# A change to a kernel

A Trainium2 kernel in raw Bass. Each change is traced through the code before it is run; then its result is given, and at the end why.

## The inputs

The reference program's inputs, by name, type and shape:

~~~text
L0_attn_a_hidden_states: float32 [2, 1024, 128]
L0_attn_a_norm_w: float32 [128]
L0_attn_a_W_in: float32 [128, 512]
L0_attn_a_conv_w: float32 [256, 1, 4]
L0_attn_a_W_x: float32 [256, 96]
L0_attn_a_W_dt: float32 [64, 256]
L0_attn_a_b_dt: float32 [256]
L0_attn_a_A_log: float32 [256, 16]
L0_attn_a_D_param: float32 [256]
L0_attn_a_W_out: float32 [256, 128]
L0_attn_b_W_query: float32 [128, 128]
L0_attn_b_W_key: float32 [128, 128]
L0_attn_b_W_value: float32 [128, 128]
L0_ffn_W1: float32 [128, 512]
L0_ffn_b1: float32 [512]
L0_ffn_quantum_phases: float32 [512]
L0_ffn_quantum_weights_real: float32 [512]
L0_ffn_quantum_weights_imag: float32 [512]
L0_ffn_W2: float32 [512, 128]
L0_ffn_b2: float32 [128]
~~~

## The kernel

This version passes the check below. Parts that the changes do not touch are left out, as marked.

~~~python
from contextlib import ExitStack
import numpy as np
import concourse.bass as bass
from concourse import mybir
ALU = mybir.AluOpType
ACT = mybir.ActivationFunctionType
AX_X = mybir.AxisListType.X
F32 = mybir.dt.float32
BF16 = mybir.dt.bfloat16
P = 128
BATCH, SEQ, D = 2, 1024, 128
TILES = SEQ // P
E, NST, RANK, KCONV = 256, 16, 64, 4
EH = E // P
F = 512
FC = F // P
CH = 512
NCH = SEQ // CH
TPC = CH // P
B_ROWS, C_ROWS, LOW_ROWS = (0, 64, 96), 32, 96
SLOTS = 4
STEPS = NST * EH
NPT = 4
# ... lines 24 to 28 left out
TENTH_TURN = float(np.float32(0.1 / TWO_PI))
# ... lines 30 to 34 left out
DA, BB, YY, SIDE = 0, 2, 3, 5
# ... lines 36 to 41 left out
ALONE = (
    [("x_in", 0)] + convolved(0, 0) + [("taps", 0), ("x_out", 0, 1), ("x_out", 0, 0), ("softplus_tables", 0)]
    + [("norm_rest", 0), ("xdb", 0), ("xdb_out", 0), ("dt", 0, 0), ("dt", 0, 1), ("softplus", 0)]
    + [("b3_high", 0), ("b3_rest", 0), ("b3_mid", 0), ("b3_low", 0), ("du", 0), ("turn", 1)]
)
BESIDE = [
# ... lines 48 to 56 left out
    [("softplus", 1), ("norm", 1, 5), ("turn", 3), ("b3_rest", 1), ("x", 2, 0, 0)],
    [("du", 1), ("turned", 3), ("b3_mid", 1), ("b3_sub", 1), ("x", 2, 0, 1)],
    [("b3_low", 1), ("x_out", 2, 0), ("x", 2, 1, 0)],
# ... lines 60 to 63 left out
    [("x", 3, 1, 0), ("w_folded", 0)],
    [("x1", 1, 6)],
    [("x_out", 3, 1), ("silu", 2)],
    [],
    [("xdb", 2)],
    [("xdb_out", 2), ("xdb", 3)],
# ... lines 70 to 82 stand in the diff
GROUPS = [h for h in HALVES if h[0] != "norm3"]
# ... lines 84 to 90 stand in the diff
    return KEY.index(m - after) if m - after in KEY else None
MIDWAY = {17: [("x", 3, 1, 1)], 24: [("dt", 3, 1)]}
NORM_PARTS = 3
for _p in range(NORM_PARTS):
    BESIDE[24].append(("half_norm", 0, _p))
def side_use(step):
    name, k = step[:2]
    if name == "half_turn":
        return [("half", k, 1)]
    if name in ("turn", "xdb", "w_turn", "w_fold") or name == "b3_rest" and k:
# ... lines 101 to 103 left out
    if name in ("z", "dt") or name == "x" and step[3] == 0:
        return [(f"{name}{step[2]}", k, 1)]
# ... lines 106 to 114 left out
FIRST, DONE = {}, {}
FIXED = {("half", 4): SIDE + 2, ("half", 10): DA}
POOL_STATES = tuple(range(NPT - 1, NST, 2))
B_FIRST = 2
BANK, BEFORE = [], []
# ... lines 120 to 125 left out
    DONE[_s, _b] = len(BANK)
def build(nc, hidden, norm_w, w_in, conv_w, w_x, w_dt, b_dt, a_log, d_param, w_out,
          w_q, w_k, w_v, w1, b1, phases, q_real, q_imag, w2, b2, out):
    with ExitStack() as ctx:
        def sb(name, shape, dt=F32):
            return ctx.enter_context(nc.sbuf_tensor(name, shape, dt))
        def sem(name):
            return ctx.enter_context(nc.semaphore(name))
# ... lines 134 to 147 left out
        a_sb = sb("a_sb", [P, EH, NST])
# ... lines 149 to 176 left out
        zs = sb("zs", [P, BATCH, EH, SEQ])
        delta = sb("delta", [P, BATCH, EH, SEQ])
        du = sb("du", [P, BATCH, EH, SEQ])
        xdb = sb("xdb", [P, SEQ])
        ebuf = sb("ebuf", [P, SEQ])
        sbuf_ = sb("sbuf_", [P, EH, SEQ])
        s2buf = sb("s2buf", [P, EH, SEQ])
        c_all = sb("c_all", [P, NST, CH])
        dbu = sb("dbu", [P, SLOTS, CH])
        hs = sb("hs", [P, SLOTS, CH])
        b_rows = sb("b_rows", [P, len(POOL_STATES), CH])
        prod = sb("prod", [P, SLOTS, CH])
        state = sb("state", [P, STEPS])
        y2 = sb("y2", [P, EH, CH])
# ... lines 191 to 193 left out
        convw_sb = hs[:, 0:E * KCONV // CH, :].rearrange("p s t -> p (s t)")
        b3_rest = y2[:, EH - 1, :]
# ... lines 196 to 199 left out
        def as_slots(t):
            return t.rearrange("p h (s t) -> p (h s) t", t=CH)
        wqk_sb = sbuf_[:, 0, 0:2 * D].rearrange("p (j d) -> p j d", d=D)
        wqkT_sb = sbuf_[:, 0, 2 * D:4 * D].rearrange("p (j d) -> p j d", d=D)
        turn, whole = as_slots(sbuf_[:, :, :]), as_slots(s2buf[:, :, :])
        part = whole
# ... lines 206 to 211 stand in the diff
        bc_dram = nc.dram_tensor("bc_scratch", [BATCH, 2 * NST, SEQ], F32, kind="Internal").ap()
        ps = ctx.enter_context(nc.psum_tensor("ps", [P, 8, CH], F32))
        x_loaded = [sem(f"x_loaded{b}") for b in range(BATCH)]
        mamba_w_loaded = sem("mamba_w_loaded")
        x_rest_loaded = sem("x_rest_loaded")
# ... lines 217 to 237 left out
        side_filled = sem("side_filled")
        side_copied = sem("side_copied")
# ... lines 240 to 252 left out
        b3_ready = sem("b3_ready")
        b2_split = sem("b2_split")
        b3_less_mid = sem("b3_less_mid")
        xn_scales = sem("xn_scales")
        du_ready = sem("du_ready")
# ... lines 258 to 263 stand in the diff
        b_rest_loaded = sem("b_rest_loaded")
        pool_dbu_ready = sem("pool_dbu_ready")
        h_ready = sem("h_ready")
        prod_ready = sem("prod_ready")
        y_added = sem("y_added")
        y2_ready = sem("y2_ready")
# ... lines 270 to 277 left out
        out_read = sem("out_read")
# ... lines 279 to 289 left out
        class Chain:
            def __init__(self, eng, s):
                self.eng, self.s, self.n = eng, s, 0
            def add(self, ins):
# ... lines 294 to 297 left out
            def link(self, ins):
                self.add(ins)
                self.wait()
        def is0(v):
            return isinstance(v, int) and v == 0
        x_dram = hidden.rearrange("b (t p) d -> b p t d", p=P)
        out_dram = out.rearrange("b (t p) d -> b p t d", p=P)
        def x_of(b):
            return x_tok[:, b * TILES:(b + 1) * TILES, :]
        def half_of(b, h):
            return x_of(b)[:, h * HT:(h + 1) * HT, :]
        def flat(ap):
# ... lines 310 to 315 stand in the diff
            return (side_copied, DONE["b3_rest", k]) if k else (b3_ready, 1)
        def xT_of(b):
            return xnT[:, b, KCONV - 1:]
        def col(J):
            return slice(J % TILES, J % TILES + 1)
        def turned_out(i):
            last = max([-1] + [j for j in range(i) if HALVES[j][2] == HALVES[i][2]])
            return DONE["half", last] if last >= 0 else DONE["turn", NCH + HALVES[i][2]]
# ... lines 324 to 331 left out
        def _(sp):
            sp.dma_start(half_of(0, 0), x_dram[0][:, 0:HT, :]).then_inc(x_loaded[0], 16)
            sp.dma_start(theta[:, :], phases.rearrange("(p c) -> p c", c=FC)).then_inc(theta_loaded, 16)
            sp.dma_start(normw_sb[:, :], norm_w.rearrange("(p o) -> p o", o=1)).then_inc(win_loaded, 16)
            sp.dma_start(win_sb[:, :], w_in).then_inc(win_loaded, 16)
            sp.dma_start(convw_sb, conv_w.rearrange("e o k -> (e o k)").partition_broadcast(P)).then_inc(conv_w_loaded, 16)
            sp.dma_start(wx_sb[:, :, :], w_x.rearrange("(p c) r -> p c r", c=EH)).then_inc(wx_loaded, 16)
            sp.dma_start(a_sb[:, :, :], a_log.rearrange("(p c) n -> p c n", c=EH)).then_inc(small_w_loaded, 16)
            sp.dma_start(bdt_sb[:, :], b_dt.rearrange("(p c) -> p c", c=EH)).then_inc(small_w_loaded, 16)
            sp.dma_start(dpar_sb[:, :], d_param.rearrange("(p c) -> p c", c=EH)).then_inc(small_w_loaded, 16)
            sp.dma_start(taps[:, :, :], conv_w.rearrange("(p c) o k -> p c (o k)", c=EH)).then_inc(taps_loaded, 16)
            sp.dma_start(half_of(0, 1), x_dram[0][:, HT:, :]).then_inc(x_rest_loaded, 16)
            sp.wait_ge(wdt_cleared, 1)
            for j in range(RANK // NST):
                sp.dma_start(wdt_sb[32 * j + NST:32 * (j + 1), :], w_dt[j * NST:(j + 1) * NST, :]).then_inc(mamba_w_loaded, 16)
            sp.dma_start(wout_sb[:, :, :], w_out.rearrange("(p c) d -> p c d", c=EH)).then_inc(mamba_w_loaded, 16)
            sp.dma_start(x_of(1), x_dram[1]).then_inc(x_loaded[1], 16)
            for dst, src in ((b1_sb, b1), (wr_sb, q_real), (wi_sb, q_imag)):
                sp.dma_start(dst[:, :], src.rearrange("(p c) -> p c", c=FC)).then_inc(late_w_loaded, 16)
            sp.dma_start(b2_sb[:, :], b2.partition_broadcast(P)).then_inc(late_w_loaded, 16)
            sp.dma_start(w1_sb[:, :], w1).then_inc(late_w_loaded, 16)
            sp.dma_start(w2_sb[:, :, :], w2.rearrange("(p c) d -> p c d", c=FC)).then_inc(late_w_loaded, 16)
            for dst, src in ((wqk_sb[:, 0, :], w_q), (wqk_sb[:, 1, :], w_k), (wv_sb[:, :], w_v)):
                sp.dma_start(dst, src).then_inc(late_w_loaded, 16)
            for q in range(BATCH * NCH):
                b, c = q // NCH, q % NCH
                sp.wait_ge(side_copied, DONE["xdb", q])
# ... lines 359 to 364 stand in the diff
                            sp.wait_ge(pool_dbu_ready, len(POOL_STATES) * q)
                        src = bc_dram[b, NPT - 1:NPT + 2 * B_FIRST - 2:2, c * CH:(c + 1) * CH].partition_broadcast(P)
                        sp.dma_start(b_rows[:, 0:B_FIRST, :], src).then_inc(b_loaded, 16)
                    if g == (NST // 2 - 1 if q else 2):
                        src = bc_dram[b, NPT - 1 + 2 * B_FIRST:NST:2, c * CH:(c + 1) * CH].partition_broadcast(P)
                        sp.dma_start(b_rows[:, B_FIRST:, :], src).then_inc(b_rest_loaded, 16)
                    if q:
                        sp.wait_ge(prod_ready, STEPS * (q - 1) + 4 * (g + 1))
                    src = bc_dram[b, NST + 2 * g:NST + 2 * g + 2, c * CH:(c + 1) * CH].partition_broadcast(P)
                    sp.dma_start(c_all[:, 2 * g:2 * g + 2, :], src).then_inc(c_loaded, 16)
                    sp.wait_ge(c_loaded, 16 * (q * NST // 2 + g + 1))
            finals = [g for g in GROUPS if g[0] == "norm4"]
            for i, (_, b, h) in enumerate(finals):
                sp.wait_ge(x_final, i + 1)
                sp.dma_start(out_dram[b][:, h * HT:(h + 1) * HT, :], half_of(b, h)).then_inc(stored, 16)
            sp.wait_ge(stored, 16 * len(finals))
        @block.gpsimd
        def _(pool):
# ... lines 383 to 395 left out
            g.tensor_tensor(sel[:, :], selected(B_ROWS[0]), selected(B_ROWS[1]), ALU.add).then_inc(sel_made, 1)
            pool.wait_ge(sel_made, 1)
            g.tensor_tensor(sel[:, :], sel[:, :], selected(B_ROWS[2]), ALU.add).then_inc(sel_made, 1)
# ... lines 399 to 401 left out
            def root(n):
                if n < ROOTS_FIRST:
                    lo, hi = ((0, HT), (HT, TILES), (0, TILES), (0, TILES), (0, TILES))[n]
                    src, dst = (var_ln, rstd) if n in (2, 4) else (var_eps, rstd2)
                else:
                    h = HALVES[n - ROOTS_FIRST][2]
                    lo, hi, src, dst = h * HT, (h + 1) * HT, var_eps, rstd
                pool.wait_ge(var_ready, n + 1)
                g.tensor_tensor(dst[:, lo:hi], src[:, lo:hi], minus_half[:, lo:hi], ALU.pow).then_inc(root_ready, 1)
# ... lines 411 to 431 left out
            def products(q, i, r):
                k = i * (2 * NPT) + (q * STEPS + 2 * r)
                c_row = flat(c_all[:, bass.ds(i * NPT + r, 1), :])
                for h in range(EH):
                    if h == 0 and r % 2 == 0:
                        pool.wait_ge(c_loaded, i * 32 + (16 * (q * NST // 2 + r // 2 + 1)))
                    pool.wait_ge(h_ready, k + (h + 1))
                    if not (q == 0 and is0(i) and r < 2):
                        pool.wait_ge(y_added, k + (h + 1 - SLOTS))
                    if not isinstance(i, int):
                        pool.nop(nofuse=True)
                    sl = (2 * r + h) % SLOTS
                    g.tensor_tensor(prod[:, sl, :], hs[:, sl, :], c_row, ALU.mult).then_inc(prod_ready, 1)
                if i * NPT + r + 2 in POOL_STATES:
                    b, c = q // NCH, q % NCH
                    row = POOL_STATES.index(i * NPT + r + 2)
                    pool.wait_ge(b_loaded if row < B_FIRST else b_rest_loaded, 16 * (q + 1))
                    pool.wait_ge(du_ready, q + 1)
                    g.tensor_tensor(dbu[:, SLOTS - 1, :], b_rows[:, row, :], du[:, b, 1, c * CH:(c + 1) * CH], ALU.mult)\
                        .then_inc(pool_dbu_ready, 1)
            def step(name, k, *args):
                if name == "root":
                    root(k)
                elif name == "split_b2":
                    split_b2()
                elif name == "half_norm" and args[0] == NORM_PARTS - 1:
                    normalise(k)
                elif name == "du" and k >= NCH:
                    delta_u(k)
# ... lines 461 to 468 left out
            def delta_u(k):
                b = k // NCH
                pool.wait_ge(side_copied, DONE["dt1", k])
                g.tensor_tensor(du[:, b, :, cols(k)], delta[:, b, :, cols(k)], u[:, b, :, cols(k)], ALU.mult).then_inc(du_ready, 1)
            def beside(n):
                for st in BESIDE[n]:
                    step(*st)
            for q in range(NCH):
# ... lines 477 to 486 stand in the diff
                if m == 23:
                    normalise(4)
                elif m == 28:
                    normalise(5)
            root(ROOTS_FIRST + 6)
# ... lines 492 to 497 left out
        def _(act):
# ... lines 499 to 506 left out
            def copy_out(use, dsts, bias=None, func=None, uses=1, first=0):
                for t, dst in enumerate(dsts):
                    w = FIRST[use] + first + t
                    act.wait_ge(side_filled, w + 1)
                    src = ps[:, BANK[w], :]
                    if func is not None and bias is None:
                        s.activation(dst, src, func).then_inc(side_copied, 1)
                    elif func is not None:
                        s.activation(dst, src, func, bias=bias).then_inc(side_copied, 1)
                    else:
                        s.copy(dst, src).then_inc(side_copied, uses)
            def halves(ap):
                return [ap[:, t * CH:(t + 1) * CH] for t in range(2)]
# ... lines 520 to 524 left out
            def step(name, k, *args):
                b = k // NCH
                if name == "w_turned":
                    w = FIRST["w_turn", k]
                    act.wait_ge(side_filled, w + 1)
                    s.copy(flat(wqkT_sb[:, :, :]), ps[:, BANK[w], 0:2 * D]).then_inc(side_copied, 1)
                elif name == "w_folded":
                    w = FIRST["w_fold", k]
                    act.wait_ge(side_filled, w + 1)
                    s.activation(wm_sb[:, :], ps[:, BANK[w], 0:D], ACT.Identity, scale=QK).then_inc(side_copied, 1)
                elif name == "turned":
# ... lines 536 to 541 stand in the diff
                        act.wait_ge(convolved_alone, KCONV)
                        s.activation(u[:, b, h, cols(k)], u[:, b, h, cols(k)], ACT.Silu).then_inc(side_copied, 1)
                        return
                    copy_out((f"{name[0]}{h}", k), [(u if name == "x_out" else zs)[:, b, h, cols(k)]], func=ACT.Silu if (name, k) == ("x_out", 0) else None)
                elif name == "silu":
                    act.wait_ge(side_copied, DONE["x1", 1 if k == 1 else k + 1])
                    silu_sin_tables()
                    if k == 1:
                        s.activation(u[:, b, :, cols(k)], u[:, b, :, cols(k)], ACT.Silu).then_inc(u_ready, 1)
                        act.wait_ge(side_copied, DONE["z1", 0])
                        s.activation(zs[:, b, :, cols(0)], zs[:, b, :, cols(0)], ACT.Silu).then_inc(z_ready, 1)
# ... lines 553 to 562 left out
                elif name == "softplus":
                    if k:
                        softplus_tables()
                    for kk in range(k, k + 1 if k < NCH else k + NCH):
                        for h in range(EH):
                            copy_out((f"dt{h}", kk), [delta[:, b, h, cols(kk)]], bias=bdt_sb[:, h:h + 1], func=ACT.Softplus)
                    exp_tables()
                elif name == "b3_high" and k:
                    act.wait_ge(side_copied, DONE["xdb", k])
                    act.wait_ge(b3_rest_ready, 1)
                    s.copy(b3[:, b, cols(k)], b3_full(k)).then_inc(b3_high, 1)
                elif name == "b3_mid" and k:
                    w = FIRST["b3_rest", k]
                    act.wait_ge(side_filled, w + 1)
                    s.copy(b3[B_ROWS[1]:, b, cols(k)], ps[B_ROWS[1]:, BANK[w], :]).then_inc(b3_mid_ready, 1)
                elif name == "b3_low" and k:
                    act.wait_ge(b3_less_mid, k)
                    s.copy(b3[LOW_ROWS:, b, cols(k)], ps[LOW_ROWS:, BANK[FIRST["b3_rest", k]], :]).then_inc(side_copied, 1)
                elif name == "xn":
                    lo, hi = args
                    act.wait_ge(xn_scales, 1)
                    for t in range(lo, hi):
                        ins = s.activation(xn[:, t, :], x_of(k)[:, t, :], ACT.Identity, scale=rstd2[:, t:t + 1], bias=minus_mean_rstd2[:, t:t + 1])
                    if hi % HT == 0:
                        ins.then_inc(xn_ready, 1)
                elif name == "x1":
# ... lines 589 to 591 left out
                    for t in range(lo, lo + 2):
                        ins = s.activation(x_of(k)[:, t, :], x_of(k)[:, t, :], ACT.Identity, scale=one_rstd[:, t:t + 1],
# ... lines 594 to 596 left out
            def beside(n):
                for st in BESIDE[n]:
                    step(*st)
            def decays(q, i, r):
                b, c = q // NCH, q % NCH
                k = i * (2 * NPT) + (q * STEPS + 2 * r)
                for h in range(EH):
# ... lines 604 to 613 stand in the diff
                    chain.add(s.copy(state[:, j:j + 1], hs[:, j % SLOTS, CH - 1:CH]))
            def mamba_out(q):
                copy_out(("out", q), [y2[:, 0, :]])
            def ffn(groups, aside):
                units = [FC * g_ + f for g_ in groups for f in range(FC)]
                late = {0: (1, 4), 2: (1,), 6: (1, 2)}[groups[0]]
                def turns(U):
                    act.wait_ge(hid_in_psum, U + 1)
                    s.activation(turn[:, U % SLOTS, :], ps[:, UP[(U - units[0]) % 3], :], ACT.Identity, bias=b1_turns[:, U % FC:U % FC + 1],
                                 scale=TENTH_TURN).then_inc(turns_ready, 1)
# ... lines 624 to 626 left out
                def sine(U):
                    act.wait_ge(part_ready, U + 1)
                    s.activation(sn[:, U % SLOTS, :], part[:, U % SLOTS, :], ACT.Sin, scale=-2 * PI_LO).then_inc(sin_ready, 1)
# ... lines 630 to 650 left out
            def pT_copy(J, par, low, high, reuse):
# ... lines 652 to 655 left out
                s.copy(flat(pT_b[:, 0:4, :]), ps[:, low, :]).then_inc(pT_low, 1)
                if high is not None:
                    act.wait_ge(pT_in_psum, J * 2 + 2)
                    s.copy(flat(pT_b[:, 4:8, :]), ps[:, high, :]).then_inc(pT_high, 1)
            exp_tables()
            for st in TURN_FIRST:
                step(*st)
            act.wait_ge(small_w_loaded, 16 * N_SMALL)
            s.activation(a_sb[:, :, :], a_sb[:, :, :], ACT.Exp).then_inc(a_exp, 1)
# ... lines 665 to 667 left out
            for st in ALONE:
                step(*st)
            act.wait_ge(a_ready, 1)
            for q in range(NCH):
                act.wait_ge(du_ready, q + 1)
                for n in range(NST):
                    decays(q, n // NPT, n % NPT)
# ... lines 675 to 677 left out
                        mamba_out(q - 1)
                    beside(NST * q + n)
            def aside(n):
                if n == 1:
                    act.wait_ge(side_copied, DONE["z1", 1])
# ... lines 683 to 710 stand in the diff
                    probabilities(J, 0, SIDE, 1 if J else 0)
                J = key_tile_at(m, 3)
                if J is not None:
                    pT_copy(J, 0, SIDE, SIDE + 1, 1 if J else 0)
                if m == 28:
# ... lines 716 to 757 left out
        def _(dve):
# ... lines 759 to 762 left out
            def variance(lo, hi):
                chain.wait()
                v_.tensor_scalar(var_eps[:, lo:hi], mv[:, lo:hi, 1], LN_EPS, None, ALU.add).then_inc(var_ready, 1)
            def twice_normed(lo, hi):
                chain.wait()
                v_.tensor_scalar(var_eps[:, lo:hi], mv[:, lo:hi, 1], 1.0 + RMS_EPS, RMS_EPS * LN_EPS, ALU.mult, ALU.add).then_inc(var_ready, 1)
            def normed_once():
                v_.tensor_scalar(var_ln[:, :], mv[:, :, 1], LN_EPS, None, ALU.add).then_inc(var_ready, 1)
# ... lines 771 to 799 left out
            def norm_step(b, p):
# ... lines 801 to 805 left out
                elif p == 5:
# ... lines 807 to 810 left out
                    v_.scalar_tensor_tensor(minus_mean_rstd[:, :], mv[:, :, 0], -1.0, rstd[:, :], ALU.mult, ALU.mult).then_inc(x1_scales, 1)
                elif p == 4:
                    root_known(3)
                    v_.scalar_tensor_tensor(minus_mean_rstd2[:, :], mv[:, :, 0], -1.0, rstd2[:, :], ALU.mult, ALU.mult).then_inc(xn_scales, 1)
            def step(name, k, *args):
                b = k // NCH
                if name == "norm":
                    norm_step(k, *args)
                elif name == "taps":
                    taps_alone()
                elif name == "norm_rest":
                    norm_rest()
                elif name == "coef":
                    coefficients()
                elif name == "half_norm":
                    half_norm(k, args)
                elif name == "b3_high" and k == 0:
                    dve.wait_ge(side_copied, DONE["xdb", k])
                    v_.tensor_copy(b3[:, b, cols(k)], b3_full(k)).then_inc(b3_high, 1)
                elif name == "b3_mid" and k == 0:
                    dve.wait_ge(b3_rest_ready, k + 1)
                    v_.tensor_copy(b3[B_ROWS[1]:, b, cols(k)], b3_rest[B_ROWS[1]:, :]).then_inc(b3_mid_ready, 1)
                elif name == "b3_rest" and k == 0:
                    dve.wait_ge(b3_high, k + 1)
                    low = slice(B_ROWS[1], P)
                    v_.tensor_tensor(b3_rest[low, :], b3_full(k)[low, :], b3[low, b, cols(k)], ALU.subtract).then_inc(b3_rest_ready, 1)
                elif name == "b3_low" and k == 0:
                    dve.wait_ge(b3_mid_ready, k + 1)
                    low = b3[LOW_ROWS:, b, cols(k)]
                    v_.tensor_tensor(low, b3_rest[LOW_ROWS:, :], low, ALU.subtract).then_inc(b3_ready, 1)
                elif name == "du" and k < NCH:
                    if k:
                        dve.wait_ge(side_copied, DONE["dt1", k])
                        v_.tensor_tensor(du[:, b, :, cols(k)], delta[:, b, :, cols(k)], u[:, b, :, cols(k)], ALU.mult).then_inc(du_ready, 1)
                        return
                    for h in range(EH):
                        dve.wait_ge(side_copied, DONE[f"dt{h}", k])
                        ins = v_.tensor_tensor(du[:, b, h, cols(k)], delta[:, b, h, cols(k)], u[:, b, h, cols(k)], ALU.mult)
                    ins.then_inc(du_ready, 1)
            def beside(n):
                for st in BESIDE[n]:
                    step(*st)
            def drive(q, i, r):
                b, c = q // NCH, q % NCH
                for h in range(EH):
                    if h == 0:
                        dve.wait_ge(B_ready, i * NPT + (q * NST + r + 1))
                    if not (q == 0 and is0(i) and r < 2):
                        dve.wait_ge(h_ready, i * (2 * NPT) + (q * STEPS + 2 * r + h + 1 - SLOTS))
                    if i * NPT + r in POOL_STATES and h == 1:
                        continue
                    v_.tensor_tensor(dbu[:, (2 * r + h) % SLOTS, :], ps[:, BB, :], du[:, b, h, c * CH:(c + 1) * CH], ALU.mult)\
                        .then_inc(dbu_ready, EH if i * NPT + r in POOL_STATES else 1)
            def scan(q, i, r):
                c = q % NCH
                k = i * (2 * NPT) + (q * STEPS + 2 * r)
                for h in range(EH):
                    sl = (2 * r + h) % SLOTS
                    if i * NPT + r in POOL_STATES and h == 1:
# ... lines 870 to 880 stand in the diff
                drive(q, 0, 0)
            def scan_state(q, i, r):
                first = (q, i, r) == (0, 0, 0)
                if first:
                    scan(q, i, r)
                if not (isinstance(i, int) and i * NPT + r == NST - 1):
                    drive(q, i + (r + 1) // NPT, (r + 1) % NPT)
                if q % NCH and i * NPT + r == 1:
                    gate(q - 1)
                if not first:
                    scan(q, i, r)
            def gate(q):
                b, c = q // NCH, q % NCH
                dve.wait_ge(y_added, STEPS * (q + 1))
                dve.wait_ge(z_ready, min(q + 1, NCH + 1))
                for h in range(EH):
                    v_.tensor_tensor(y2[:, h, :], ps[:, YY + h, :], zs[:, b, h, c * CH:(c + 1) * CH], ALU.mult).then_inc(y2_ready, 1)
            def add_mamba(q):
# ... lines 899 to 901 left out
                if q == NCH:
                    dve.wait_ge(y_projected, 1)
                    src = ps[:, SIDE + 2, :]
                elif q % NCH:
                    dve.wait_ge(side_filled, DONE["out", q])
                    src = ps[:, BANK[FIRST["out", q]], :]
                else:
                    dve.wait_ge(side_copied, DONE["out", q])
                    src = y2[:, 0, :]
                v_.tensor_tensor(xs, src, xs, ALU.add).then_inc(mamba_added, 1)
# ... lines 912 to 918 left out
            def ffn(groups, aside):
                units = [FC * g_ + f for g_ in groups for f in range(FC)]
                def minus_part(U):
                    sl = U % SLOTS
# ... lines 923 to 925 left out
                def quantum(U):
                    sl, f = U % SLOTS, U % FC
# ... lines 928 to 932 left out
                def relu(U):
                    sl, f = U % SLOTS, U % FC
                    dve.wait_ge(q_ready, U + 1)
                    v_.tensor_scalar(act_sb[:, sl, :], act_sb[:, sl, :], b1_sb[:, f:f + 1], 0.0, ALU.add, ALU.max).then_inc(act_ready, 1)
                def add_out(g_):
# ... lines 938 to 940 left out
                    v_.tensor_tensor(xs, ps[:, SUM[g_ % 2], :], xs, ALU.add).then_inc(out_read, 1)
                    dve.wait_ge(out_read, g_ + 1)
# ... lines 943 to 968 left out
            def add_attention(J, bank):
# ... lines 970 to 972 left out
                v_.scalar_tensor_tensor(xs, ps[:, bank, 0:D], rinv[:, col(J)], xs, ALU.mult, ALU.add).then_inc(attn_added, 1)
# ... lines 974 to 987 left out
            v_.tensor_scalar(win_sb[:, :], win_sb[:, :], normw_sb[:, :], None, ALU.mult).then_inc(win_scaled, 1)
            dve.wait_ge(conv_w_loaded, 16)
            dve.wait_ge(win_scaled, 1)
            def scaled_taps(h):
                for tap in range(KCONV):
                    v_.tensor_tensor(wconv_v[:, tap, h, :], win_v[:, 0, h, :], convw_v[:, tap, h, :], ALU.mult).then_inc(wconv_ready, 1)
# ... lines 994 to 1001 left out
            v_.tensor_scalar(a_sb[:, :, :], a_sb[:, :, :], -1.0, None, ALU.mult).then_inc(a_ready, 1)
            def taps_alone():
                dve.wait_ge(taps_loaded, 16)
                dve.wait_ge(side_filled, DONE["x1", 0])
                src, dst = ps[:, BANK[FIRST["x1", 0]], :], u[:, 0, 1, 0:CH]
                v_.tensor_scalar(dst, src, taps[:, 1, KCONV - 1:KCONV], None, ALU.mult).then_inc(convolved_alone, 1)
                for d in range(1, KCONV):
                    dve.wait_ge(convolved_alone, d)
                    v_.scalar_tensor_tensor(dst[:, d:], src[:, :CH - d], taps[:, 1, KCONV - 1 - d:KCONV - d], dst[:, d:],
                                            ALU.mult, ALU.add).then_inc(convolved_alone, 1)
            def norm_rest():
# ... lines 1013 to 1022 left out
                for h in range(EH):
                    v_.tensor_scalar(diag_d[:, h, :], ident[:, :], dpar_sb[:, h:h + 1], None, ALU.mult).then_inc(diag_ready, 1)
            def coefficients():
                dve.wait_ge(late_w_loaded, 16 * N_LATE)
                dve.wait_ge(trig_done, 1)
                chain.link(v_.tensor_tensor(trig[:, 6, :], trig[:, 5, :], wr_sb[:, :], ALU.mult))
                chain.link(v_.tensor_tensor(trig[:, 7, :], trig[:, 4, :], wi_sb[:, :], ALU.mult))
                chain.link(v_.tensor_tensor(trig[:, 6, :], trig[:, 6, :], trig[:, 7, :], ALU.add))
                chain.link(v_.tensor_tensor(trig[:, 6, :], trig[:, 6, :], wi_sb[:, :], ALU.mult))
                chain.link(v_.tensor_scalar(coef[:, :], trig[:, 6, :], 0.1, None, ALU.mult))
                chain.link(v_.scalar_tensor_tensor(b1_turns[:, :], b1_sb[:, :], TENTH_TURN, rho_turns[:, :], ALU.mult, ALU.add))
            for st in ALONE:
                step(*st)
            first_drive(0)
            for q in range(NCH):
                for n in range(NST):
                    scan_state(q, n // NPT, n % NPT)
# ... lines 1040 to 1042 left out
                if q < NCH - 1:
                    first_drive(q + 1)
            def aside(n, j):
                if (n, j) == (1, 1):
                    gate(NCH - 1)
                elif (n, j) == (2, 1):
                    add_mamba(NCH - 1)
                    half_norm(1)
                elif (n, j) == (3, 1):
# ... lines 1052 to 1062 stand in the diff
                    add_mamba(NCH)
                if m == 23:
                    half_norm(4)
                if m == 28:
                    half_norm(5)
                if m == 2 * NST - 1:
# ... lines 1069 to 1078 left out
                if m == NST - 1:
                    first_drive(q + 1)
# ... lines 1081 to 1140 left out
        def _(pe):
            mm = nc.tensor.matmul
            def side_bank(use, t):
                w = FIRST[use] + t
                if BEFORE[w]:
                    pe.wait_ge(side_copied, BEFORE[w])
                return BANK[w]
            def half_turn(i):
# ... lines 1149 to 1154 left out
            def step(name, k, *args):
# ... lines 1156 to 1162 left out
                elif name == "w_fold":
                    pe.wait_ge(side_copied, DONE["w_turn", k])
# ... lines 1165 to 1185 left out
                elif name == "x_in":
                    pe.wait_ge(side_copied, DONE["turn", k])
                    mm(ps[:, side_bank(("x1", k), 0), :], win_v[:, 0, 1, :], xT_of(b)[:, cols(k)], start=True, stop=True)\
                        .then_inc(side_filled, 1)
                elif name == "x":
# ... lines 1191 to 1194 left out
                    if h == 0 and part == 0:
                        pe.wait_ge(side_copied, DONE["turn", k])
# ... lines 1197 to 1208 left out
                elif name == "xdb":
# ... lines 1210 to 1214 left out
                    for j, h in enumerate((0, 1) if k else (1, 0)):
                        if k == 0:
                            pe.wait_ge(side_copied, FIRST["x1", 0] + 1 + j)
                        ins = mm(ps[:, bank, :], wproj[:, h, :], u[:, b, h, cols(k)], start=(j == 0), stop=(j == EH - 1))
                    ins.then_inc(side_filled, 1)
                elif name == "dt":
# ... lines 1221 to 1223 left out
                    if h == 0:
                        pe.wait_ge(side_copied, DONE["xdb", k])
                    mm(ps[:, side_bank((f"dt{h}", k), 0), :], wdt_v[:, h, :], xdb[:, cols(k)], start=True, stop=True)\
                        .then_inc(side_filled, 1)
            def beside(n):
                for st in BESIDE[n]:
                    step(*st)
            def b_row(q, i, r):
                b, c = q // NCH, q % NCH
# ... lines 1233 to 1239 stand in the diff
                    mm(ps[:, YY + h, :], ident[:, :], prod[:, (2 * r + h) % SLOTS, :], start=is0(i) and r == 0, stop=True,
                       skip_group_check=True).then_inc(y_added, 1)
            def y_of_u(q, h):
                b, c = q // NCH, q % NCH
                mm(ps[:, YY + h, :], diag_d[:, h, :], u[:, b, h, c * CH:(c + 1) * CH], start=False, stop=True, skip_group_check=True)
            def scan_state(q, i, r):
                state_n = i * NPT + r if isinstance(i, int) else None
                if state_n == 0 and q % NCH == 0:
                    if q == 0:
                        pe.wait_ge(b3_ready, 1)
                        b_row(q, 0, 0)
                    b_row(q, 0, 1)
                if state_n == 0 and q % NCH:
                    b_row(q, 0, 1)
                if state_n != NST - 2 and state_n != NST - 1:
                    b_row(q, i + (r + 2) // NPT, (r + 2) % NPT)
                if state_n == NST - 1 and q % NCH < NCH - 1:
                    pe.wait_ge(*b3_split(q + 1))
                    b_row(q + 1, 0, 0)
                if q < NCH:
                    for st in MIDWAY.get(q * NST + state_n, []):
                        step(*st)
                if state_n == 1 and q:
                    pe.wait_ge(y2_ready, EH * q)
                if state_n in Y_OF_U[q]:
                    y_of_u(q, Y_OF_U[q].index(state_n))
                if state_n != 0:
                    y_sum(q, i - (1 if r == 0 else 0), (r - 1) % NPT)
                elif q % NCH:
                    y_sum(q - 1, NST // NPT - 1, NPT - 1)
            def project_y(q):
                pe.wait_ge(y2_ready, EH * (q + 1))
                if q >= NCH:
                    pe.wait_ge(attn_added, (q - NCH + 1) * NPT)
# ... lines 1274 to 1279 left out
            def up(U, first):
# ... lines 1281 to 1283 left out
                if U % FC == 0:
                    pe.wait_ge(side_copied, DONE["half", HALVES.index(GROUPS[U // FC])])
                mm(ps[:, UP[(U - first) % 3], :], w1_v[:, U % FC, :], xT_of(b)[:, cols(h)], start=True, stop=True).then_inc(hid_in_psum, 1)
            def ffn(groups, aside, gated=0, split=(), begun=1):
                units = [FC * g_ + f for g_ in groups for f in range(FC)]
                def down(U):
                    g_, f = U // FC, U % FC
                    if U == units[0] and gated:
                        pe.wait_ge(y2_ready, gated)
                    if f == 0 and g_ >= 2:
                        pe.wait_ge(out_read, g_ - 1)
# ... lines 1295 to 1313 left out
            def k_folded(b, h):
                pe.wait_ge(side_copied, DONE["half", HALVES.index(("norm3", b, h))])
# ... lines 1316 to 1344 left out
            for st in TURN_FIRST + ALONE:
                step(*st)
            pe.wait_ge(consts_made, 2)
            pe.wait_ge(diag_ready, EH)
            for q in range(NCH):
                for n in range(NST):
                    if q and n == NST - 1:
                        pe.wait_ge(late_w_loaded, 16 * N_LATE)
                        pe.wait_ge(dbu_ready, STEPS * NCH)
                        up(0, 0)
                    scan_state(q, n // NPT, n % NPT)
                    beside(NST * q + n)
                    if q and n == 3:
                        project_y(q - 1)
            pe.wait_ge(h_ready, STEPS * NCH)
# ... lines 1360 to 1365 stand in the diff
                    half_turn(1)
                    up(4, 0)
                    up(5, 0)
# ... lines 1369 to 1395 stand in the diff
                J = key_tile_at(m, 1)
                if J:
                    if m > 27:
                        pe.wait_ge(side_copied, DONE["half", 4])
                    elif m > PROJECT:
# ... lines 1401 to 1403 left out
                if J is not None:
                    pe.wait_ge(side_copied, DONE["kv", (0, 1)])
# ... lines 1406 to 1408 left out
                    if J == TILES - 1:
                        pe.wait_ge(attn_added, TILES - 2)
                        half_turn(4)
# ... lines 1412 to 1414 left out
            pe.wait_ge(h_ready, STEPS * NCH * BATCH)
            def aside(n, j):
                if (n, j) == (0, 0):
                    y_sum(2 * NCH - 1, NST // NPT - 1, NPT - 1)
                elif (n, j) == (2, 0):
                    project_y(2 * NCH - 1)
                elif (n, j) == (5, 1):
                    half_turn(6)
# ... lines 1423 to 1438 left out
            pe.wait_ge(side_copied, DONE["half", 9])
            scores1(0)
            pe.wait_ge(out_read, 5)
# ... lines 1442 to 1445 left out
            pe.wait_ge(side_copied, DONE["kv", (1, 1)])
            pe.wait_ge(out_read, 6)
# ... lines 1448 to 1470 left out
def kernel(**inputs):
# ... lines 1472 to 1475 left out
    for name in _INS:
        a = np.ascontiguousarray(inputs[name])
        arrays[f"in_{name}_dram"] = a
        args.append(nc.dram_tensor(f"in_{name}_dram", a.shape, mybir.dt.from_np(a.dtype), kind="ExternalInput").ap())
    for i, (shape, dtype) in enumerate(_OUTS):
        args.append(nc.dram_tensor(f"out_{i}_dram", shape, mybir.dt.from_np(np.dtype(dtype)), kind="ExternalOutput").ap())
# ... lines 1482 to 1484 left out
~~~

## The check

Each version is built for the chip and then run in the instruction-level simulator with its race detector on. The run must end, and the outputs must be finite and agree with the reference within bounds. A version can fail by a data race, a semaphore race, a deadlock, NaN or inf, wrong values, a read of memory that it has not written, or a refusal by the build. The simulator fills memory that was never written with NaN and refuses most reads of bytes that still belong to an earlier tile.

## Change 1, to the kernel above

~~~diff
--- before.py
+++ after.py
@@ -70,13 +70,13 @@
     [("xdb_out", 3), ("b3_high", 2), ("dt", 2, 0), ("dt", 2, 1)],
     [("dt", 3, 0)],
     [("softplus", 2)],
-    [("b3_rest", 2)],
+    [("b3_rest", 2), ("early", 0)],
     [("b3_mid", 2), ("b3_sub", 2), ("z", 2, 0), ("z", 2, 1), ("b3_high", 3)],
     [("b3_low", 2)] + outs("z", 2) + [("z", 3, 0), ("du", 2)],
-    [("z", 3, 1), ("half_turn", 0)],
+    [("z", 3, 1), ("half_turn", 0), ("early", 1)],
     outs("z", 3) + [("half_turned", 0), ("b3_rest", 3)],
-    [("b3_mid", 3), ("b3_sub", 3)],
-    [("b3_low", 3)],
+    [],
+    [("b3_mid", 3)],
 ]
 HALVES = [("norm2", 0, 0), ("norm2", 0, 1), ("norm3", 0, 0), ("norm3", 0, 1), ("norm4", 0, 0), ("norm2", 1, 0),
           ("norm2", 1, 1), ("norm4", 0, 1), ("norm3", 1, 0), ("norm3", 1, 1), ("norm4", 1, 0), ("norm4", 1, 1)]
@@ -84,7 +84,8 @@
 ROOTS_FIRST = 5
 HT = TILES // 2
 AHEAD = 3
-KEY = (4, 7, 10, 14, 17, 21, 24, 27)
+KEY = (6, 9, 12, 15, 18, 21, 24, 27)
+EARLY = 2
 PROJECT = 20
 Y_OF_U = ((2, 3), (2, 3), (6, 9), (3, 7))
 def key_tile_at(m, after):
@@ -206,6 +207,7 @@
         sn, act_sb = as_slots(delta[:, 0, :, :]), as_slots(u[:, 0, :, :])
         pm = zs[:, :, :, :].rearrange("p b h t -> p (b h) t")
         pT = delta[:, :, :, :].rearrange("p b h (i d) -> p b h i d", d=P)
+        early_rows = ebuf[:, :].rearrange("p (r t) -> p r t", t=CH)
         vt = ebuf[:, :].rearrange("p (i d) -> p i d", d=D)
         def kT(b):
             return du[:, b, 1, :]
@@ -258,6 +260,8 @@
         c_stored = sem("c_stored")
         c_loaded = sem("c_loaded")
         dA_ready = sem("dA_ready")
+        early_decay = sem("early_decay")
+        early_loaded = sem("early_loaded")
         B_ready = sem("B_ready")
         dbu_ready = sem("dbu_ready")
         b_loaded = sem("b_loaded")
@@ -310,6 +314,12 @@
             return ap.rearrange("p a t -> p (a t)")
         def cols(k):
             return slice(k % NCH * CH, (k % NCH + 1) * CH)
+        def is_early(q, i, r):
+            return q == NCH and is0(i) and r < EARLY
+        def decay_of(q, i, r, h):
+            if is_early(q, i, r):
+                return (du, zs)[r][:, 0, h, 0:CH]
+            return ps[:, DA + h, :]
         def b3_full(k):
             return xdb[:, cols(k)]
         def b3_split(k):
@@ -359,6 +369,9 @@
                 sp.dma_start(bc_dram[b, NST:, c * CH:(c + 1) * CH], xdb[C_ROWS:C_ROWS + NST, cols(q)]).then_inc(c_stored, 16)
                 sp.dma_start(bc_dram[b, 0:NST, c * CH:(c + 1) * CH], xdb[0:NST, cols(q)]).then_inc(c_stored, 16)
                 sp.wait_ge(c_stored, 32 * (q + 1))
+                if q == NCH:
+                    src = bc_dram[b, 0:EARLY, c * CH:(c + 1) * CH].partition_broadcast(P)
+                    sp.dma_start(early_rows[:, :, :], src).then_inc(early_loaded, 16)
                 for g in range(NST // 2):
                     if g == (NST // 2 - 1 if q else 1):
                         if q:
@@ -477,10 +490,18 @@
                 for n in range(NST):
                     products(q, n // NPT, n % NPT)
                     beside(NST * q + n)
+            pool.wait_ge(early_loaded, 16)
+            pool.wait_ge(du_ready, NCH + 1)
+            pool.wait_ge(h_ready, STEPS * NCH)
+            for r in range(EARLY):
+                for h in range(EH):
+                    g.tensor_tensor(dbu[:, 2 * r + h, :], early_rows[:, r, :], du[:, 1, h, 0:CH], ALU.mult).then_inc(dbu_ready, 1)
             root(ROOTS_FIRST + 1)
+            products(NCH, 0, 0)
             normalise(2)
+            products(NCH, 0, 1)
             normalise(3)
-            for m in range(2 * NST):
+            for m in range(EARLY, 2 * NST):
                 products(NCH + m // NST, m % NST // NPT, m % NPT)
                 if m == 5:
                     delta_u(NCH + 1)
@@ -536,6 +557,8 @@
                     copy_out(("turn", k), [xT_of(b)[:, cols(k)]])
                 elif name == "half_turned":
                     half_turned(k)
+                elif name == "early":
+                    early_decays(k)
                 elif name in ("x_out", "z_out"):
                     h = args[0]
                     if (name, k, h) == ("x_out", 0, 1):
@@ -604,10 +627,24 @@
                     if not (q == 0 and is0(i) and r == 0):
                         act.wait_ge(h_ready, k + (h - 1))
                     s.activation(ps[:, DA + h, :], delta[:, b, h, c * CH:(c + 1) * CH], ACT.Exp,
-                                 scale=a_sb[:, h, bass.ds(i * NPT + r, 1)]).then_inc(dA_ready, 1)
+                                 scale=a_sb[:, h, bass.ds(i * NPT + r, 1)])\
+                        .then_inc(dA_ready, EARLY * EH + 1 if (q, i, r, h) == (NCH, 0, EARLY, 0) else 1)
                     if c == 0 and not (is0(i) and r == 0):
                         sl = (2 * r + h - 2) % SLOTS
                         s.copy(state[:, bass.ds(i * (2 * NPT) + (2 * r + h - 2), 1)], hs[:, sl, CH - 1:CH])
+            def early_decays(r):
+                act.wait_ge(side_copied, DONE["dt1", NCH])
+                if r == 0:
+                    act.wait_ge(dbu_ready, STEPS)
+                    act.wait_ge(pool_dbu_ready, len(POOL_STATES))
+                else:
+                    act.wait_ge(y2_ready, EH)
+                for h in range(EH):
+                    s.activation(decay_of(NCH, 0, r, h), delta[:, 1, h, 0:CH], ACT.Exp, scale=a_sb[:, h, r:r + 1]).then_inc(early_decay, 1)
+            def first_states():
+                act.wait_ge(h_ready, STEPS * NCH + EH)
+                for h in range(EH):
+                    s.copy(state[:, h:h + 1], hs[:, h, CH - 1:CH])
             def last_states(q):
                 for j in range(STEPS - 2, STEPS):
                     act.wait_ge(h_ready, q * STEPS + j + 1)
@@ -683,28 +720,31 @@
                     s.activation(zs[:, 0, :, cols(1)], zs[:, 0, :, cols(1)], ACT.Silu).then_inc(z_ready, 1)
                 elif n == 3:
                     s.activation(zs[:, 1, :, :], zs[:, 1, :, :], ACT.Silu).then_inc(z_ready, 1)
+                elif n == 2:
+                    step("b3_low", NCH + 1)
                 elif n == 4:
                     half_turned(1)
             ffn((0, 1), aside)
             exp_tables()
             act.wait_ge(q_ready, 2 * FC)
-            for m in range(2 * NST):
+            first_states()
+            for m in range(EARLY, 2 * NST):
                 q, n = NCH + m // NST, m % NST
-                if n == 0:
+                if m in (EARLY, NST):
                     act.wait_ge(du_ready, q + 1)
                 decays(q, n // NPT, n % NPT)
                 if m == NST:
                     last_states(q - 1)
-                if m == 0:
+                if m == 2:
                     half_turned(2)
-                elif m == 1:
+                elif m == 3:
                     kv_copy(0, 0, 0)
                     kv_copy(0, 0, 1)
-                elif m == 2:
+                elif m == 4:
                     half_turned(3)
-                elif m == 3:
+                elif m == 5:
                     kv_copy(0, 1, 0)
-                elif m == 4:
+                elif m == 6:
                     kv_copy(0, 1, 1)
                 J = key_tile_at(m, 2)
                 if J is not None:
@@ -870,11 +910,14 @@
                         dve.wait_ge(pool_dbu_ready, len(POOL_STATES) * q + POOL_STATES.index(i * NPT + r) + 1)
                     else:
                         dve.wait_ge(dbu_ready, k + (h + 1))
-                    dve.wait_ge(dA_ready, k + (h + 1))
+                    if is_early(q, i, r):
+                        dve.wait_ge(early_decay, 2 * r + h + 1)
+                    else:
+                        dve.wait_ge(dA_ready, k + (h + 1))
                     if not (q == 0 and is0(i) and r < 2):
                         dve.wait_ge(prod_ready, k + (h + 1 - SLOTS))
                     initial = 0.0 if c == 0 else state[:, bass.ds(i * (2 * NPT) + (2 * r + h), 1)]
-                    v_.tensor_tensor_scan(hs[:, sl, :], ps[:, DA + h, :], dbu[:, sl, :], initial, ALU.mult, ALU.add)\
+                    v_.tensor_tensor_scan(hs[:, sl, :], decay_of(q, i, r, h), dbu[:, sl, :], initial, ALU.mult, ALU.add)\
                         .then_inc(h_ready, 1)
             def first_drive(q):
                 dve.wait_ge(du_ready, q + 1)
@@ -1052,11 +1095,14 @@
                     half_normalise(1)
                 elif (n, j) == (6, 0):
                     half_norm(2)
+                elif (n, j) == (4, 1):
+                    scan(NCH, 0, 0)
                 elif (n, j) == (9, 0):
-                    first_drive(NCH)
+                    drive(NCH, 0, EARLY)
+                    scan(NCH, 0, 1)
             ffn((0, 1), aside)
             half_norm(3)
-            for m in range(2 * NST):
+            for m in range(EARLY, 2 * NST):
                 q, n = NCH + m // NST, m % NST
                 scan_state(q, n // NPT, n % NPT)
                 if m == PROJECT + 1:
@@ -1233,7 +1279,7 @@
                 if not (q == 0 and is0(i) and r == 0):
                     pe.wait_ge(dbu_ready, i * (2 * NPT) + (q * STEPS + 2 * r))
                 mm(ps[:, BB, :], flat(bsel[:, bass.ds(i * NPT + r, 1), :]), b3[:, b, c * CH:(c + 1) * CH],
-                   start=True, stop=True).then_inc(B_ready, 1)
+                   start=True, stop=True).then_inc(B_ready, EARLY + 1 if (q, i, r) == (NCH, 0, EARLY) else 1)
             def y_sum(q, i, r):
                 for h in range(EH):
                     pe.wait_ge(prod_ready, i * (2 * NPT) + (q * STEPS + 2 * r + h + 1))
@@ -1360,6 +1406,7 @@
             def aside(n, j):
                 if (n, j) == (0, 0):
                     y_sum(NCH - 1, NST // NPT - 1, NPT - 1)
+                    step("b3_sub", NCH + 1)
                 elif (n, j) == (1, 1):
                     project_y(NCH - 1)
                 elif (n, j) == (3, 0):
@@ -1369,27 +1416,29 @@
                 elif (n, j) == (8, 0):
                     pe.wait_ge(q_ready, 2 * FC - 1)
                     pe.wait_ge(*b3_split(NCH))
-                    b_row(NCH, 0, 0)
+                    b_row(NCH, 0, EARLY)
             ffn((0, 1), aside, EH * NCH, (2, 3))
             half_turn(2)
-            for m in range(2 * NST):
+            pe.wait_ge(out_read, 2)
+            pe.wait_ge(y2_ready, EH * NCH)
+            y_sum(NCH, 0, 0)
+            b_row(NCH, 0, EARLY + 1)
+            for m in range(EARLY, 2 * NST):
                 q, n = NCH + m // NST, m % NST
                 if m == 2 * NST - 1:
                     pe.wait_ge(dbu_ready, STEPS * NCH * BATCH)
                     up(2 * FC, 2 * FC)
                     p_v(TILES - 1, 0, SIDE + 2, 1)
                     half_turn(5)
-                if m == 1:
-                    pe.wait_ge(out_read, 2)
                 scan_state(q, n // NPT, n % NPT)
-                if m == 0:
+                if m == 2:
                     k_folded(0, 0)
                     values(0, 0)
-                elif m == 1:
+                elif m == 3:
                     half_turn(3)
-                elif m == 2:
+                elif m == 4:
                     k_folded(0, 1)
-                elif m == 3:
+                elif m == 5:
                     values(0, 1)
                 elif m == PROJECT:
                     project_y(NCH)
~~~

### Trace

1. The diff, hunk by hunk.
 - BESIDE: ("early",0) at index 25 and ("early",1) at 28. b3_sub 3 and b3_low 3 leave; b3_mid 3 stays at 31.
 - KEY becomes 6,9,...,27; EARLY = 2.
 - `early_rows` is a view of `ebuf` (2 x 512 fp32); two new semaphores.
 - `decay_of` gives du[:,0,h,0:512] or zs[:,0,h,0:512] for chunk 2, states 0 and 1.
 - SP loads B rows 0 and 1 into early_rows.
 - Pool makes dbu slots 0..3, increments dbu_ready, and places two products by hand.
 - ACT: early_decays, first_states, a dA_ready jump of 5, loop from m=2.
 - DVE: scans at (4,1) and (9,0), drive of state 2, loop from m=2.
 - PE: B_ready jump of 3, b3_sub at (0,0), b_row(2,0,2), y_sum(2,0,0), b_row(2,0,3), loop from m=2.

2. Is dbu_ready still unambiguous with two incrementing engines? Chunks 0 and 1 leave it at 64. State 15 adds 2 in one instruction, so the scan's wait for 63 already implies 64. Pool adds only after `pool.wait_ge(h_ready, STEPS * NCH)`, giving 65..68. DVE waits 65 and 66 at (4,1). At (9,0) it issues drive(2,0,2), which adds two more, before scan(2,0,1) waits for 67 and 68. Could the drive's increments stand in for Pool's? The drive waits B_ready >= 0+32+2+1 = 35, and PE's b_row(2,0,2) first waits dbu_ready >= 64+4 = 68. All four Pool writes have therefore landed. The drive takes the count to 70, which is what b_row(2,0,3) waits for. The later total is 68+28 = 96 per three chunks, and 128 at the end.

3. B_ready: 32, then +3 = 35, then b_row(2,0,3) makes 36; drive(2,0,3) waits 32+3+1 = 36. scan_state(2,0,2) on PE issues b_row(2,1,0), state 4, and waits dbu_ready >= 72, after state 3's drive. No row is missing or made twice.

4. dA_ready: 64, then `EARLY * EH + 1` = 5 makes 69. scan(2,0,2) waits 68+1 = 69 for h=0 and 70 for h=1. A middle trip, state 8: k = 80, waits 81, and the count is 64+5+11 = 80 before it and 81 after it. The last trip of chunk 2 ends at 96. These agree.

5. The early decay buffers. r=0 overwrites du[:,0,:,0:512]. Its readers are chunk 0's DVE drives and Pool dbu products. `act.wait_ge(dbu_ready, STEPS)` closes the first and pool_dbu_ready >= 7 the second. r=1 overwrites zs[:,0,:,0:512], read by gate(0), which adds two to y2_ready; the wait is EH = 2. gate(1) reads columns 512 and up. Source delta[:,1,h,0:512] is written by softplus(2) at index 24 on the same ACT queue, before index 25; its read is of data filled through DONE["dt1",2]. Same-engine order is also backed by the side_copied wait. exp_tables() ran at the end of softplus(2).

6. Who overwrites those bytes later? kT(0) is du[:,0,1,:], and pm covers zs. kv_copy(0,0,0) comes at m=3, after decays(2,0,3), which waits h_ready >= 70-1 = 69. Both early scans (h_ready 66 and 68) are done by then. probabilities start at m=8. The Silu at n==3 touches only zs[:,1].

7. early_rows. bc_dram is read after `sp.wait_ge(c_stored, 32 * (q + 1))`, with both stores counted, so data exists. Pool waits early_loaded 16. vt, over the same bytes, is filled only by kv copies from m=3 on, beyond h_ready 69, hence beyond Pool's last read. Any earlier readers of ebuf would stand in omitted lines; the SP queue has passed DONE["xdb",2] by then. That part cannot be decided here.

8. Pool's writes to dbu slots 0..3: the last readers are the scans of states 14 and 15 of chunk 1, covered by h_ready 64. du[:,1] has du_ready >= 3. first_drive's du_ready wait is gone on DVE, yet scan(2,0,0) waits dbu_ready 65, which follows Pool's du_ready wait, so drive(2,0,2) is ordered. products(2,0,1) also makes state 3's dbu in slot 3, after h_ready 68, the last read of slot 3.

9. hs and state. scan(2,0,0) waits prod_ready 61 and 62, freeing slots 0 and 1. Its operands are SBUF tensors from partition 0, the same quadrant, as the Trainium skill's VectorE page asks. first_states waits h_ready 66 and copies columns 0 and 1. Slots 0 and 1 are rewritten by scan(2,0,2), which waits dA_ready 69 from an ACT instruction behind those copies; ScalarE is strict FIFO by the TensorE page. decays(2,0,2) copies slots 2 and 3 to columns 2 and 3 after h_ready 67 and 68. All columns are written before chunk 3 reads them.

10. PSUM. y_sum(2,0,0) with start=True writes banks 3 and 4 after out_read 2 and y2_ready 4, the two waits previously met at m=1. b_row(2,0,2) keeps the q_ready >= 7 and b3_split(2) waits. ACT's DA writes come after q_ready 8. Early decays use SBUF, so no bank is shared with the FFN.

11. Is there a cycle? Pool: dbu for states 0 and 1 (needs h_ready 64), root 6 (half_norm(1), DVE (2,1)), products(2,0,0) (DVE (4,1)), normalise(2) (DVE (6,0)), products(2,0,1) (DVE (9,0)), normalise(3). DVE at (3,1) needs root 6, which precedes the first product. DVE (9,0) needs PE (8,0), which needs Pool's first four products only. PE after the FFN needs normalise(2) and prod_ready 66, both ahead of anything blocked. The slots drain in order.

12. The b3 move. b3_mid 3 at index 31 reads the bank filled at 29. b3_sub at PE (0,0) follows, and b3_low waits b3_less_mid 3 at ACT n==2, ahead of half_turned(1) at n==4. half_turned(0) still precedes it, so ACT's copies keep their order. b_row(3,0,0) waits b3_split(3). Does ("out",1) release its bank on side_copied before b3_low? The add printed increments mamba_added only; the releasing line is omitted. It stays a residual doubt.

13. KEY. The kv steps and KEY[0] both shift by two. J=3 is at 15, J=4 at 18, and project_y(2) at m=20 waits attn_added 4. DVE adds Mamba at m=21, so tile 3's addition must be placed no later. If it hangs on key 4 plus one or two, it lands at 19 or 20. The calls to add_attention are omitted.

14. Weighing. No printed line gives a fault. The riskiest new access is the dbu write by Pool beside DVE's drive, closed by the dbu_ready >= 68 wait inside b_row(2,0,2). What remains lies in omitted lines: any earlier use of ebuf, side bank accounting, add_attention's position. The forecast is that the version passes; a race on one of those would be the next most likely end.

Verdict before the run: it passes the check (chance of passing: 80 in 100).

### Result

The version passed the check. It also gave the right result on a Trainium2 chip.

## Why change 1 passed

A near version failed with a data race:

~~~text
RaceCondition: Single-core race (core 0)
READ(delta) without proper synchronization with prior op WRITE(delta) which is Activation instruction #144, but this READ is only synchronized with Activation instructions through #143.
Prior Instruction I-1125 : ACT Activation wait:S[side_filled]>=30 out=[dt.float32@delta_set+3072:[[4096, 128], [1, 512]]] in=[dt.float32@ps_set+3584:[[4096, 128], [1, 512]], dt.float32@bdt_sb_set+1:[[2, 128], [1, 1]], 1, 0] func=ActivationFunctionType.Softplus  update:S[side_copied]++1
[cut]
~~~

From that version to this one:

~~~diff
--- before.py
+++ after.py
@@ -634,4 +634,5 @@
                         s.copy(state[:, bass.ds(i * (2 * NPT) + (2 * r + h - 2), 1)], hs[:, sl, CH - 1:CH])
             def early_decays(r):
+                act.wait_ge(side_copied, DONE["dt1", NCH])
                 if r == 0:
                     act.wait_ge(dbu_ready, STEPS)
~~~

`early_decays` reads `delta[:, 1, h, 0:CH]`, which the Softplus activations on the same ACT queue have just written. In the version that passed, `act.wait_ge(side_copied, DONE["dt1", NCH])` stands at the head of `early_decays`, so both Softplus writes have completed before either Exp reads.

The near version lacked exactly that line. Its message names write I-1125: a Softplus into `delta` at element offset 3072 per partition. With 2048 elements per batch and 1024 per half, that is batch 1, half 1, columns 0 to 511, the h=1 source of the early decays. The read "is only synchronized with Activation instructions through #143", while the write is #144. The message does not name the reader. It is likely the h=1 Exp of `("early", 0)`, the next step after `("softplus", 2)`. The other r=0 waits, `dbu_ready` at 32 and `pool_dbu_ready` at 7, concern chunk 0 and say nothing of this write.

The rule comes from the message and the one-line repair: ACT program order does not order the read after the write, a completion wait does. The Trainium skill's VectorE page supports it, with a ScalarE accumulator output read stale when used as the next op's scale without a semaphore. The near version on a chip: not run.

The trace in hindsight. The forecast was right. Step 5 touched the deciding line but undervalued it: "Same-engine order is also backed by the side_copied wait". That wait is what orders the pair; being "on the same ACT queue, before index 25" did not satisfy the detector. Step 14 then named Pool's dbu write as riskiest and missed this read. Step 1 also misread the diff: `("b3_mid", 3)` does not stay at index 31, it moves there from index 30; step 12 uses the right index.

Recounted and sound: 68, 70 and 72 for `dbu_ready`, 35 and 36 for `B_ready`, 69 and 81 for `dA_ready`, `h_ready` 66 to 68, `prod_ready` 61 and 62.

Steps 7, 12 and 13 left doubts on omitted lines, and step 11 assumed where roots and half turns wait. The pass shows that none of these fails the check; step 13's placement of `add_attention` stays a guess.

To carry over. When an added ScalarE instruction reads a buffer that an earlier ScalarE instruction wrote, look for a completion wait covering that exact write (here both halves), and do not accept queue order or waits on older chunks in its place.
